# First version of a fused layer: layer norm, 16-head relative-position attention and a per-channel FFN, in two hand-synchronised blocks

A Trainium2 kernel in raw Bass, reviewed for correctness before it was run.

## The reference

~~~python
import numpy as np
import jax
import jax.numpy as jnp
def _softmax(x, axis=-1):
    return jax.nn.softmax(x, axis=axis)
def _gelu(x):
    return jax.nn.gelu(x, approximate=True)
def _silu(x):
    return jax.nn.silu(x)
def _sigmoid(x):
    return jax.nn.sigmoid(x)
def _layernorm(x, axis=-1, eps=1e-05):
    m = jnp.mean(x, axis=axis, keepdims=True)
    v = jnp.var(x, axis=axis, keepdims=True)
    return (x - m) / jnp.sqrt(v + eps)
def _scatter_add(tgt, idx, src, axis=0):
    return tgt.at[idx].add(src)
def _segment_sum(src, seg, n):
    return jax.ops.segment_sum(src, seg, n)
kernel_name = 'mk_prb_d1_jaxref_r8_ffd176'
def setup_inputs(seed: int=0):
    np.random.seed(seed)
    _w = jnp.asarray
    def _L0_attn_setup():
        import jax, jax.numpy as jnp
        import numpy as np
        HIDDEN = 128
        NUM_HEADS = 16
        HEAD = HIDDEN // NUM_HEADS
        LEFT = 64
        RIGHT = 8
        NUM_POS = LEFT + RIGHT + 1
        key = jax.random.key(seed)
        ks = jax.random.split(key, 10)
        s = 1.0 / np.sqrt(HIDDEN)
        return {'hidden_states': jax.random.normal(ks[0], (4, 256, HIDDEN), jnp.float32), 'Wq': jax.random.normal(ks[1], (HIDDEN, HIDDEN), jnp.float32) * s, 'bq': jax.random.normal(ks[2], (HIDDEN,), jnp.float32) * 0.01, 'Wk': jax.random.normal(ks[3], (HIDDEN, HIDDEN), jnp.float32) * s, 'bk': jax.random.normal(ks[4], (HIDDEN,), jnp.float32) * 0.01, 'Wv': jax.random.normal(ks[5], (HIDDEN, HIDDEN), jnp.float32) * s, 'bv': jax.random.normal(ks[6], (HIDDEN,), jnp.float32) * 0.01, 'Wo': jax.random.normal(ks[7], (HIDDEN, HIDDEN), jnp.float32) * s, 'bo': jax.random.normal(ks[8], (HIDDEN,), jnp.float32) * 0.01, 'dist_emb': jax.random.normal(ks[9], (NUM_POS, HEAD), jnp.float32)}
    _L0_attn_in = _L0_attn_setup()
    def _L0_ffn_setup():
        import jax, jax.numpy as jnp
        import numpy as np
        D_MODEL = 128
        M = 64
        INNER = 16
        key = jax.random.key(seed)
        ks = jax.random.split(key, 9)
        def init(k, shape, fan_in):
            bound = 1.0 / np.sqrt(fan_in)
            return jax.random.uniform(k, shape, jnp.float32, -bound, bound)
        x = jax.random.normal(ks[0], (16, 512, D_MODEL), dtype=jnp.float32)
        Win = init(ks[1], (D_MODEL, M), D_MODEL)
        bin_ = init(ks[2], (M,), D_MODEL)
        W1 = init(ks[3], (M, INNER), 1)
        b1 = init(ks[4], (M, INNER), 1)
        W2 = init(ks[5], (M, INNER), INNER)
        b2 = init(ks[6], (M,), INNER)
        Wout = init(ks[7], (M, D_MODEL), M)
        bout = init(ks[8], (D_MODEL,), M)
        return {'x': x, 'Win': Win, 'bin_': bin_, 'W1': W1, 'b1': b1, 'W2': W2, 'b2': b2, 'Wout': Wout, 'bout': bout}
    _L0_ffn_in = _L0_ffn_setup()
    _d = {'L0_attn_hidden_states': _L0_attn_in['hidden_states'], 'L0_attn_Wq': _L0_attn_in['Wq'], 'L0_attn_bq': _L0_attn_in['bq'], 'L0_attn_Wk': _L0_attn_in['Wk'], 'L0_attn_bk': _L0_attn_in['bk'], 'L0_attn_Wv': _L0_attn_in['Wv'], 'L0_attn_bv': _L0_attn_in['bv'], 'L0_attn_Wo': _L0_attn_in['Wo'], 'L0_attn_bo': _L0_attn_in['bo'], 'L0_attn_dist_emb': _L0_attn_in['dist_emb'], 'L0_ffn_Win': _L0_ffn_in['Win'], 'L0_ffn_bin_': _L0_ffn_in['bin_'], 'L0_ffn_W1': _L0_ffn_in['W1'], 'L0_ffn_b1': _L0_ffn_in['b1'], 'L0_ffn_W2': _L0_ffn_in['W2'], 'L0_ffn_b2': _L0_ffn_in['b2'], 'L0_ffn_Wout': _L0_ffn_in['Wout'], 'L0_ffn_bout': _L0_ffn_in['bout']}
    _x0 = _d['L0_attn_hidden_states']
    _d['L0_attn_hidden_states'] = jax.random.normal(jax.random.fold_in(jax.random.key(seed), 1), (8, 512, 128), dtype=_x0.dtype)
    del _x0
    return _d
def reference(L0_attn_hidden_states, L0_attn_Wq, L0_attn_bq, L0_attn_Wk, L0_attn_bk, L0_attn_Wv, L0_attn_bv, L0_attn_Wo, L0_attn_bo, L0_attn_dist_emb, L0_ffn_Win, L0_ffn_bin_, L0_ffn_W1, L0_ffn_b1, L0_ffn_W2, L0_ffn_b2, L0_ffn_Wout, L0_ffn_bout):
    def _L0_attn_ref(hidden_states, Wq, bq, Wk, bk, Wv, bv, Wo, bo, dist_emb):
        import jax, jax.numpy as jnp
        import numpy as np
        HIDDEN = 128
        NUM_HEADS = 16
        HEAD = HIDDEN // NUM_HEADS
        LEFT = 64
        RIGHT = 8
        NUM_POS = LEFT + RIGHT + 1
        B, L, H = hidden_states.shape
        scale = 1.0 / np.sqrt(HEAD)
        def proj(W, b):
            return (hidden_states @ W.T + b).reshape(B, L, NUM_HEADS, HEAD).transpose(0, 2, 1, 3)
        q = proj(Wq, bq)
        k = proj(Wk, bk)
        v = proj(Wv, bv)
        attn = jnp.einsum('bhld,bhrd->bhlr', q, k) * scale
        dist = jnp.arange(L)[None, :] - jnp.arange(L)[:, None]
        dist = jnp.clip(dist, -LEFT, RIGHT) + LEFT
        pos_emb = dist_emb[dist]
        rel = jnp.einsum('bhld,lrd->bhlr', q, pos_emb) * scale
        attn = jax.nn.softmax(attn + rel, axis=-1)
        out = jnp.einsum('bhlr,bhrd->bhld', attn, v)
        out = out.transpose(0, 2, 1, 3).reshape(B, L, H)
        return out @ Wo.T + bo
    def _L0_ffn_ref(x, Win, bin_, W1, b1, W2, b2, Wout, bout):
        import jax, jax.numpy as jnp
        import numpy as np
        D_MODEL = 128
        M = 64
        INNER = 16
        s = jnp.einsum('btd,dm->btm', x, Win) + bin_
        h = jax.nn.relu(s[..., None] * W1 + b1)
        g = jnp.einsum('btmh,mh->btm', h, W2) + b2
        out = jnp.einsum('btm,md->btd', g, Wout) + bout
        return out
    x = L0_attn_hidden_states
    xn = _layernorm(x, axis=-1)
    x = x + _L0_attn_ref(xn, L0_attn_Wq, L0_attn_bq, L0_attn_Wk, L0_attn_bk, L0_attn_Wv, L0_attn_bv, L0_attn_Wo, L0_attn_bo, L0_attn_dist_emb) + _L0_ffn_ref(xn, L0_ffn_Win, L0_ffn_bin_, L0_ffn_W1, L0_ffn_b1, L0_ffn_W2, L0_ffn_b2, L0_ffn_Wout, L0_ffn_bout)
    return x
_drawn_inputs = setup_inputs
def setup_inputs(seed=0):
    import zlib
    import numpy as np
    out = dict(_drawn_inputs(seed))
    spreads = {}
    factors = {'L0_attn_bq': 37.514,
     'L0_attn_bk': 64.0,
     'L0_attn_bv': 5.359,
     'L0_attn_bo': 5.553,
     'L0_ffn_bin_': 8.0}
    for name, (base, spread) in spreads.items():
        noise = np.random.default_rng([zlib.crc32(name.encode()), seed]).standard_normal(out[name].shape)
        drawn = base * np.exp(spread * noise) if base else spread * noise
        out[name] = jnp.asarray(drawn.astype(out[name].dtype))
    for name, factor in factors.items():
        out[name] = (out[name] * factor).astype(out[name].dtype)
    return out
~~~

## The kernel

A first version; none has passed the check yet.

The first block normalises the input and projects q, three variants of k, and v. It splits q and k into bf16 and f16 parts, stages them in DRAM, and prepares the shifted position table, the padded output weights and the FFN input. The second block walks eight batches in two groups of eight heads, double buffered. It takes an approximate row maximum one group ahead, forms logits from split-precision products plus a Toeplitz correction near the band, and applies exp, the value product and the denominators. The FFN hidden units run on ScalarE and VectorE in the gaps, and one PSUM bank collects attention output and FFN output before the residual add.

~~~python
from contextlib import ExitStack
import concourse.bass as bass
from concourse import mybir
F32 = mybir.dt.float32
BF16 = mybir.dt.bfloat16
F16 = mybir.dt.float16
ALU = mybir.AluOpType
ACT = mybir.ActivationFunctionType
AX_X = mybir.AxisListType.X
B, L, H = 8, 512, 128
NH, D = 16, 8
LEFT, RIGHT = 64, 8
NPOS = LEFT + RIGHT + 1
M, INNER = 64, 16
P = 128
LT = L // P
BLK = P // D
NBLK = L // BLK
G = 8
NG = NH // G
Q4 = 4
NQ = G // Q4
LN_EPS = 1e-5
SCALE = float(D) ** -0.5
PROD = [(0, 0), (0, 1), (0, 2), (1, 0), (1, 1), (2, 0)]
KROWS = len(PROD) * D
MROW = KROWS
K_MID, K_LEFT, K_RIGHT = range(3)
KW = L + 2 * (L - P)
YOFF = P + LEFT - BLK
YLEN = YOFF + P + BLK
XOFF = YOFF + BLK - 1
XLEN = YLEN + BLK - 1
TPROD = [(0, 0), (0, 1), (1, 0)]
def tile_kind(rt, lt):
    return K_MID if rt == lt else K_RIGHT if lt < rt else K_LEFT
def mixed_blocks(rt, lt):
    out = []
    for g in range(P // BLK):
        d0 = (lt - rt) * P + g * BLK
        right = -d0 - (BLK - 1) >= RIGHT
        left = P - 1 - d0 <= -LEFT
        if not (right or left):
            out.append(g)
    return out
def build(nc, hidden, Wq, bq, Wk, bk, Wv, bv, Wo, bo, emb, Win, bin_, W1, b1, W2, b2, Wout, bout, out):
    qk_d = nc.dram_tensor("qk_parts", [4, 3, P, B, L], BF16, kind="Internal").ap()
    qd_d = nc.dram_tensor("q_blocked", [P, B, BLK, NBLK], BF16, kind="Internal").ap()
    qh_d = nc.dram_tensor("q_half_parts", [NG, 2, G * D, B, BLK, NBLK], F16, kind="Internal").ap()
    v_d = nc.dram_tensor("v_rows", [P, B, LT, NH, 32], F32, kind="Internal").ap()
    m_d = nc.dram_tensor("max_rows", [2, G, NBLK, BLK], BF16, kind="Internal").ap()
    ones_d = nc.dram_tensor("ones_row", [P, 2 * G * KW // P], BF16, kind="Internal").ap()
    x_t = hidden.rearrange("b (t p) f -> p b t f", p=P)
    o_t = out.rearrange("b (t p) f -> p b t f", p=P)
    with ExitStack() as whole:
        def sb(ctx, name, shape, dt):
            return ctx.enter_context(nc.sbuf_tensor(name, shape, dt))
        base = sb(whole, "base", [P, B, LT, H], F32)
        s_all = sb(whole, "s_all", [P, B, L // 2], F32)
        ident = sb(whole, "ident", [P, P], F32)
        toep = sb(whole, "toep", [P, 3, 2, YLEN], F16)
        wo_pad = sb(whole, "wo_pad", [P, NH // Q4, H], F32)
        wout2 = sb(whole, "wout2", [P, 2, H], F32)
        den_sel = sb(whole, "den_sel", [P, P], F32)
        w1c = sb(whole, "w1c", [P, INNER], F32)
        b1c = sb(whole, "b1c", [P, INNER], F32)
        w2c = sb(whole, "w2c", [P, INNER], F32)
        b2c = sb(whole, "b2c", [P, 1], F32)
        prepare(nc, sb, locals())
        attend(nc, sb, locals())
def prepare(nc, sb, t):
    x_t, base, s_all, ident, toep = t["x_t"], t["base"], t["s_all"], t["ident"], t["toep"]
    wo_pad, wout2, den_sel = t["wo_pad"], t["wout2"], t["den_sel"]
    with ExitStack() as ctx:
        def pb(name, shape, dt=F32):
            return ctx.enter_context(nc.psum_tensor(name, shape, dt))
        def sem(name):
            return ctx.enter_context(nc.semaphore(name))
        wraw = sb(ctx, "wraw", [P, 4, H], F32)
        wT = sb(ctx, "wT", [P, 4, H], F32)
        win = sb(ctx, "win", [P, M], F32)
        colb = sb(ctx, "colb", [P, 8], F32)
        colc = sb(ctx, "colc", [P, 4], F32)
        rows = sb(ctx, "rows", [P, 4, H], F32)
        emb_sb = sb(ctx, "emb_sb", [P, D], F32)
        ep = sb(ctx, "ep", [D, 3, XLEN], F32)
        eph = sb(ctx, "eph", [D, 3, 2, XLEN], F16)
        xn = sb(ctx, "xn", [P, 2, LT, H], F32)
        xT = sb(ctx, "xT", [P, 2, L], F32)
        stats = sb(ctx, "stats", [P, B, LT, 6], F32)
        mv = sb(ctx, "mv", [P, B, LT, 2], F32)
        var = sb(ctx, "var", [P, B, LT], F32)
        std = sb(ctx, "std", [P, B, LT], F32)
        rs0 = sb(ctx, "rs0", [P, B, LT], F32)
        tmp = sb(ctx, "tmp", [P, 2, B, LT], F32)
        rstd = sb(ctx, "rstd", [P, B, LT], F32)
        qkf = sb(ctx, "qkf", [P, 2, 4, L], F32)
        rem = sb(ctx, "rem", [P, 2, 4, L], F32)
        parts = sb(ctx, "parts", [P, 2, 4, 3, L], BF16)
        qd = sb(ctx, "qd", [P, 2, BLK, NBLK], BF16)
        qh = sb(ctx, "qh", [P, 2, 2, BLK, NBLK], F16)
        vrow = sb(ctx, "vrow", [P, 2, LT, NH, 32], F32)
        ps_t = pb("ps_t", [P, 2, L])
        ps_q = pb("ps_q", [P, L])
        ps_k = pb("ps_k", [P, L])
        ps_v = pb("ps_v", [P, 2, L])
        ps_s = pb("ps_s", [P, L])
        ps_w = pb("ps_w", [P, L])
        s_cst, s_x, s_ident, s_selz, s_wT, s_wTc = (sem(n) for n in ("c_cst", "c_x", "c_ident", "c_selz", "c_wT", "c_wTc"))
        s_ebT, s_ep, s_tab, s_pad, s_col, s_vec = (sem(n) for n in ("c_ebT", "c_ep", "c_tab", "c_pad", "c_col", "c_vec"))
        s_ln, s_t, s_tc, s_qk, s_v, s_s = (sem(n) for n in ("c_ln", "c_t", "c_tc", "c_qk", "c_v", "c_s"))
        s_qkf, s_sc, s_vc, s_hi, s_r, s_mid, s_lo, s_act = (sem(n) for n in ("c_qkf", "c_sc", "c_vc", "c_hi", "c_r", "c_mid", "c_lo", "c_act"))
        s_var = sem("c_var")
        s_out = [sem("c_out0"), sem("c_out1")]
        NCST = 15
        NST = 16 * 5
        with nc.Block() as block:
            @block.sync
            def _(sp):
                for n, w in enumerate(("Wq", "Wk", "Wv", "Wo")):
                    sp.dma_start(wraw[:, n], t[w]).then_inc(s_cst, 16)
                sp.dma_start(win[:], t["Win"]).then_inc(s_cst, 16)
                for b in range(B):
                    sp.dma_start(base[:, b], x_t[:, b]).then_inc(s_x, 16)
                def on_rows(v, n):
                    return bass.AP(v.tensor, v.offset, [[0, n], [1, H]])
                for n, v in enumerate(("bv", "bo", "bout")):
                    sp.dma_start(rows[:, n], on_rows(t[v], P)).then_inc(s_cst, 16)
                sp.dma_start(colb[:, 0:1], t["bq"].rearrange("(p a) -> p a", a=1)).then_inc(s_cst, 16)
                sp.dma_start(colb[:, 1:2], t["bk"].rearrange("(p a) -> p a", a=1)).then_inc(s_cst, 16)
                for n, row in ((2, 0), (3, NPOS - 1)):
                    e = t["emb"][row]
                    sp.dma_start(colb[:, n:n + 1], bass.AP(e.tensor, e.offset, [[0, NH], [1, D], [1, 1]])).then_inc(s_cst, 16)
                sp.dma_start(emb_sb[0:NPOS, :], t["emb"]).then_inc(s_cst, 16)
                for h in range(2):
                    half = slice(M * h, M * h + M)
                    sp.dma_start(colb[half, 4:5], t["bin_"].rearrange("(p a) -> p a", a=1)).then_inc(s_cst, 16)
                    sp.dma_start(t["b2c"][half], t["b2"].rearrange("(p a) -> p a", a=1)).then_inc(s_pad, 16)
                    sp.dma_start(t["w1c"][half], t["W1"]).then_inc(s_pad, 16)
                    sp.dma_start(t["b1c"][half], t["b1"]).then_inc(s_pad, 16)
                    sp.dma_start(t["w2c"][half], t["W2"]).then_inc(s_pad, 16)
                sp.wait_ge(s_ep, 3)
                for j in range(BLK):
                    sp.dma_start(toep[j * D:(j + 1) * D], eph[:, :, :, BLK - 1 - j:BLK - 1 - j + YLEN]).then_inc(s_pad, 16)
                sp.wait_ge(s_wTc, 1)
                sp.wait_ge(s_selz, 4)
                for h in range(2):
                    sp.dma_start(wout2[M * h:M * h + M, h], t["Wout"]).then_inc(s_pad, 16)
                for h in range(NH):
                    sp.dma_start(wo_pad[32 * (h % Q4):32 * (h % Q4) + D, h // Q4], wT[h * D:(h + 1) * D, 3]).then_inc(s_pad, 16)
                sp.wait_ge(s_pad, 16 * (10 + BLK + NH))
                def store(n, s):
                    sp.wait_ge(s_lo, 5 * n + 5)
                    sp.wait_ge(s_hi, 6 * n + 6)
                    sp.dma_start(t["qk_d"][:, :, :, n].rearrange("n a p l -> p (n a) l"),
                                 parts[:, s].rearrange("p n a l -> p (n a) l")).then_inc(s_out[s], 16)
                    sp.dma_start(t["qd_d"][:, n], qd[:, s]).then_inc(s_out[s], 16)
                    for hg in range(NG):
                        sp.dma_start(t["qh_d"][hg, :, :, n].rearrange("a p j g -> p a (j g)"),
                                     qh[hg * G * D:(hg + 1) * G * D, s].rearrange("p a j g -> p a (j g)")).then_inc(s_out[s], 16)
                    sp.wait_ge(s_vc, n + 3)
                    sp.dma_start(t["v_d"][:, n], vrow[:, s]).then_inc(s_out[s], 16)
                with sp.Fori(0, B // 2) as i:
                    for s in range(2):
                        store(2 * i + s, s)
                for s in range(2):
                    sp.wait_ge(s_out[s], NST * (B // 2) + 1)
            @block.gpsimd
            def _(pool):
                nc.gpsimd.memset(ident[:], 0.0).then_inc(s_selz, 1)
                nc.gpsimd.memset(den_sel[:], 0.0).then_inc(s_selz, 1)
                nc.gpsimd.memset(wo_pad[:], 0.0).then_inc(s_selz, 1)
                nc.gpsimd.memset(wout2[:], 0.0).then_inc(s_selz, 1)
                pool.wait_ge(s_selz, 4)
                nc.gpsimd.affine_select(out=ident[:], in_=ident[:], compare_op=ALU.not_equal, fill=1.0, base=0,
                                        pattern=[[-1, P]], channel_multiplier=1).then_inc(s_ident, 1)
                sel = den_sel[:].rearrange("p (h i) -> p h i", h=Q4)
                nc.gpsimd.affine_select(out=sel, in_=sel, compare_op=ALU.not_equal, fill=1.0, base=-D,
                                        pattern=[[-32, Q4], [0, 32]], channel_multiplier=1).then_inc(s_ident, 1)
            @block.tensor
            def _(pe):
                pe.wait_ge(s_cst, 16 * NCST)
                pe.wait_ge(s_ident, 2)
                for n in range(4):
                    w = nc.tensor.transpose(ps_w[:, n * H:(n + 1) * H], wraw[:, n], ident[:])
                w.then_inc(s_wT, 1)
                nc.tensor.transpose(ps_s[0:D, 0:NPOS], emb_sb[0:NPOS, :], ident[0:NPOS, 0:NPOS]).then_inc(s_ebT, 1)
                pe.wait_ge(s_wTc, 1)
                pe.wait_ge(s_ep, 1)
                with pe.Fori(0, B // 2) as i:
                    for s in range(2):
                        b = 2 * i + s
                        pe.wait_ge(s_ln, b + 1)
                        pe.wait_ge(s_tc, b + 1)
                        for n in range(LT):
                            m = nc.tensor.transpose(ps_t[:, s, n * P:(n + 1) * P], xn[:, s, n], ident[:])
                        m.then_inc(s_t, 1)
                        pe.wait_ge(s_tc, b + 2)
                        pe.wait_ge(s_qkf, 4 * b + 1)
                        nc.tensor.matmul(ps_q[:], wT[:, 0], xT[:, s], start=True, stop=True).then_inc(s_qk, 1)
                        nc.tensor.matmul(ps_k[:], wT[:, 1], xT[:, s], start=True, stop=True).then_inc(s_qk, 1)
                        pe.wait_ge(s_vc, b + 1)
                        for n in range(LT):
                            m = nc.tensor.matmul(ps_v[:, s, n * P:(n + 1) * P], xT[:, s, n * P:(n + 1) * P], wT[:, 2],
                                                 start=(n == 0), stop=True, skip_group_check=True)
                        m.then_inc(s_v, 1)
                        pe.wait_ge(s_sc, b + 1)
                        for h in range(2):
                            m = nc.tensor.matmul(ps_s[M * h:M * h + M, 0:L // 2], win[:], xT[:, s, h * (L // 2):(h + 1) * (L // 2)],
                                                 start=True, stop=True)
                        m.then_inc(s_s, 1)
            @block.vector
            def _(dve):
                cnt = [0]
                def link(ins):
                    cnt[0] += 1
                    ins.then_inc(s_vec, 1)
                    dve.wait_ge(s_vec, cnt[0])
                dve.sem_inc(s_tc, 1)
                dve.sem_inc(s_sc, 1)
                dve.sem_inc(s_vc, 2)
                nc.vector.memset(vrow[:], 0.0).then_inc(s_vec, 1)
                cnt[0] += 1
                dve.wait_ge(s_cst, 16 * NCST)
                nc.vector.tensor_scalar(colc[:, 0:1], colb[:, 0:1], SCALE, None, ALU.mult).then_inc(s_col, 1)
                nc.vector.tensor_copy(colc[:, 1:2], colb[:, 1:2]).then_inc(s_col, 1)
                nc.vector.tensor_tensor(colc[:, 2:3], colb[:, 1:2], colb[:, 2:3], ALU.add).then_inc(s_col, 1)
                nc.vector.tensor_tensor(colc[:, 3:4], colb[:, 1:2], colb[:, 3:4], ALU.add).then_inc(s_col, 1)
                link(nc.vector.tensor_tensor(rows[:, 3], rows[:, 1], rows[:, 2], ALU.add))
                dve.wait_ge(s_vec, 1)
                link(nc.vector.memset(vrow[:, :, :, :, D:D + 1], 1.0))
                dve.wait_ge(s_wT, 1)
                nc.vector.tensor_copy(wT[:].rearrange("p n f -> p (n f)"), ps_w[:]).then_inc(s_wTc, 1)
                dve.wait_ge(s_ebT, 1)
                band0 = XOFF - LEFT
                link(nc.vector.memset(ep[:, 0], 0.0))
                nc.vector.tensor_copy(ep[:, 0, band0:band0 + NPOS], ps_s[0:D, 0:NPOS]).then_inc(s_ep, 1)
                dve.wait_ge(s_ep, 1)
                e_l, e_r = ep[:, 0, band0:band0 + 1], ep[:, 0, band0 + NPOS - 1:band0 + NPOS]
                link(nc.vector.tensor_scalar(ep[:, 0, 0:band0], ep[:, 0, 0:band0], e_l, None, ALU.add))
                link(nc.vector.tensor_scalar(ep[:, 0, band0 + NPOS:XLEN], ep[:, 0, band0 + NPOS:XLEN], e_r, None, ALU.add))
                link(nc.vector.tensor_scalar(ep[:, K_LEFT], ep[:, 0], e_l, None, ALU.subtract))
                link(nc.vector.tensor_scalar(ep[:, K_RIGHT], ep[:, 0], e_r, None, ALU.subtract))
                nc.vector.tensor_copy(eph[:, :, 0], ep[:]).then_inc(s_ep, 1)
                dve.wait_ge(s_ep, 2)
                nc.vector.tensor_tensor(eph[:, :, 1], ep[:], eph[:, :, 0], ALU.subtract).then_inc(s_ep, 1)
                dve.wait_ge(s_x, 16 * B)
                for b in range(B):
                    for n in range(LT):
                        m = nc.vector.bn_stats(stats[:, b, n], base[:, b, n])
                link(m)
                for b in range(B):
                    for n in range(LT):
                        m = nc.vector.bn_aggr(mv[:, b, n], stats[:, b, n])
                link(m)
                nc.vector.tensor_scalar(var[:], mv[:, :, :, 1], LN_EPS, None, ALU.add).then_inc(s_var, 1)
                dve.wait_ge(s_var, 2)
                link(nc.vector.reciprocal(rs0[:], std[:]))
                link(nc.vector.tensor_tensor(tmp[:, 0], rs0[:], rs0[:], ALU.mult))
                link(nc.vector.tensor_tensor(tmp[:, 1], tmp[:, 0], var[:], ALU.mult))
                link(nc.vector.tensor_scalar(tmp[:, 0], tmp[:, 1], -0.5, 1.5, ALU.mult, ALU.add))
                link(nc.vector.tensor_tensor(rstd[:], rs0[:], tmp[:, 0], ALU.mult))
                with dve.Fori(0, B // 2) as i:
                    for s in range(2):
                        b = 2 * i + s
                        for n in range(LT):
                            m = nc.vector.tensor_scalar(xn[:, s, n], base[:, b, n], mv[:, b, n, 0:1], rstd[:, b, n:n + 1],
                                                        ALU.subtract, ALU.mult)
                        m.then_inc(s_ln, 1)
                        dve.wait_ge(s_t, b + 1)
                        nc.vector.tensor_copy(xT[:, s], ps_t[:, s]).then_inc(s_tc, 1)
                        nc.vector.tensor_tensor(base[:, b], base[:, b], rows[:, 3:4].broadcast_to([P, LT, H]), ALU.add)
                        for n in range(4):
                            dve.wait_ge(s_hi, 6 * b + n + 1)
                            nc.vector.tensor_tensor(rem[:, s, n], qkf[:, s, n], parts[:, s, n, 0], ALU.subtract).then_inc(s_r, 1)
                        dve.wait_ge(s_hi, 6 * b + 6)
                        nc.vector.tensor_tensor(qh[:, s, 1].rearrange("p j g -> p g j"), qkf[:, s, 0].rearrange("p (g j) -> p g j", j=BLK),
                                                qh[:, s, 0].rearrange("p j g -> p g j"), ALU.subtract).then_inc(s_lo, 1)
                        for n in range(4):
                            dve.wait_ge(s_mid, 4 * b + n + 1)
                            nc.vector.tensor_tensor(parts[:, s, n, 2], rem[:, s, n], parts[:, s, n, 1], ALU.subtract).then_inc(s_lo, 1)
                        dve.wait_ge(s_s, b + 1)
                        nc.vector.tensor_scalar(s_all[:, b], ps_s[:, 0:L // 2], colb[:, 4:5], None, ALU.add).then_inc(s_sc, 1)
                        dve.wait_ge(s_v, b + 1)
                        dve.wait_ge(s_out[s], NST * i + 1)
                        nc.vector.tensor_tensor(vrow[:, s, :, :, 0:D], ps_v[:, s].rearrange("p (n h d) -> p n h d", n=LT, h=NH),
                                                rows[:, 0:1].broadcast_to([P, LT, H]).rearrange("p n (h d) -> p n h d", h=NH),
                                                ALU.add).then_inc(s_vc, 1)
            @block.scalar
            def _(act):
                act.sem_inc(s_qkf, 1)
                for s in range(2):
                    act.sem_inc(s_out[s], 1)
                act.wait_ge(s_var, 1)
                nc.scalar.activation(std[:], var[:], ACT.Sqrt).then_inc(s_var, 1)
                act.wait_ge(s_col, 4)
                with act.Fori(0, B // 2) as i:
                    for s in range(2):
                        b = 2 * i + s
                        act.wait_ge(s_qk, 2 * b + 1)
                        act.wait_ge(s_vc, b + 1)
                        act.wait_ge(s_out[s], NST * i + 1)
                        nc.scalar.activation(qkf[:, s, 0], ps_q[:], ACT.Identity, bias=colc[:, 0:1], scale=SCALE).then_inc(s_qkf, 1)
                        act.wait_ge(s_qk, 2 * b + 2)
                        for n in range(1, 4):
                            nc.scalar.activation(qkf[:, s, n], ps_k[:], ACT.Identity, bias=colc[:, n:n + 1], scale=1.0).then_inc(s_qkf, 1)
                        for n in range(4):
                            act.wait_ge(s_qkf, 4 * b + n + 2)
                            nc.scalar.copy(parts[:, s, n, 0], qkf[:, s, n]).then_inc(s_hi, 1)
                        blocked = qkf[:, s, 0].rearrange("p (g j) -> p j g", j=BLK)
                        nc.scalar.copy(qd[:, s], blocked).then_inc(s_hi, 1)
                        nc.scalar.copy(qh[:, s, 0], blocked).then_inc(s_hi, 1)
                        for n in range(4):
                            act.wait_ge(s_r, 4 * b + n + 1)
                            nc.scalar.copy(parts[:, s, n, 1], rem[:, s, n]).then_inc(s_mid, 1)
def attend(nc, sb, t):
    base, s_all, ident, toep = t["base"], t["s_all"], t["ident"], t["toep"]
    wo_pad, wout2, den_sel = t["wo_pad"], t["wout2"], t["den_sel"]
    with ExitStack() as ctx:
        def pb(name, shape, dt=F32):
            return ctx.enter_context(nc.psum_tensor(name, shape, dt))
        def sem(name):
            return ctx.enter_context(nc.semaphore(name))
        qst = sb(ctx, "qst", [KROWS + 1, 2, G, L], BF16)
        kst = sb(ctx, "kst", [KROWS + 1, 2, G, KW], BF16)
        vt = sb(ctx, "vt", [P, 2, LT, G, 32], F32)
        bq = sb(ctx, "bq", [P, 2, 2, G * L], F16)
        bqa = sb(ctx, "bqa", [P, 2, G * L], F16)
        bd = sb(ctx, "bd", [G * D, 2, G * L], BF16)
        ka = sb(ctx, "ka", [G * D, 2, 3, L], BF16)
        prob = sb(ctx, "prob", [P, 2, LT * (P // BLK) * Q4 * BLK], F32)
        osb = sb(ctx, "osb", [P, NH // Q4, L], F32)
        rden = sb(ctx, "rden", [P, L], F32)
        s_cur = sb(ctx, "s_cur", [P, L // 2], F32)
        relu = sb(ctx, "relu", [P, 2, L // 2], F32)
        acc = sb(ctx, "acc", [P, 2, L // 2], F32)
        mcol = sb(ctx, "mcol", [P, 2, NBLK], F32)
        mrow = sb(ctx, "mrow", [NBLK, 2, P], BF16)
        ones = sb(ctx, "ones", [P, 2 * G * KW // P], BF16)
        ps_a = pb("ps_a", [P, 2, L])
        ps_b = pb("ps_b", [P, 2, 2 * L])
        ps_o = pb("ps_o", [P, L])
        ps_m = pb("ps_m", [P, L])
        d_a, d_b, d_m = ([sem(f"{n}{s}") for s in range(2)] for n in ("d_a", "d_b", "d_m"))
        s_cp = sem("s_cp")
        d_md = sem("d_md")
        s_zero, s_ones = sem("s_zero"), sem("s_ones")
        a_full, a_free = sem("a_full"), sem("a_free")
        b_full, e_done = sem("b_full"), sem("e_done")
        p_free = sem("p_free")
        o_free = sem("o_free")
        m_full, m_free = sem("m_full"), sem("m_free")
        o_done, mr_done = sem("o_done"), sem("mr_done")
        r_full, r_free = sem("r_full"), sem("r_free")
        s_vec, s_res, s_done = sem("s_vec"), sem("s_res"), sem("s_done")
        NDA = BLK + G + 3
        NDB = len(PROD) * 4 + 1 + BLK
        NU = NQ * LT * 2
        NP = NQ * LT
        APU = 3
        A_LAST = (NBLK - 1) // APU
        NMISC = 7
        def cols(kind, rt):
            return {K_MID: 0, K_LEFT: L, K_RIGHT: L + (L - P) - P}[kind] + rt * P
        def misc(b, i, last):
            return NMISC * b + 1 + (i - 1 if last and i > 4 else i)
        with nc.Block() as block:
            @block.sync
            def _(sp):
                def load_a(b, hg, s):
                    hd = slice(hg * G * D, (hg + 1) * G * D)
                    for j in range(BLK):
                        sp.dma_start(bqa[j * D:(j + 1) * D, s].rearrange("d (h j g) -> d h j g", h=G, j=BLK)[:, :, j],
                                     t["qh_d"][hg, 0, :, b, j].rearrange("(h d) g -> d h g", h=G)).then_inc(d_a[s], 16)
                    for h in range(G):
                        sp.dma_start(bd[h * D:(h + 1) * D, s, h * L:(h + 1) * L],
                                     t["qd_d"][hg * G * D + h * D:hg * G * D + (h + 1) * D, b].rearrange("p j g -> p (j g)")).then_inc(d_a[s], 16)
                    for n in range(3):
                        sp.dma_start(ka[:, s, n], t["qk_d"][1 + n, 0, hd, b]).then_inc(d_a[s], 16)
                def load_b(b, hg, s):
                    hd = slice(hg * G * D, (hg + 1) * G * D)
                    for n, (pq, pk) in enumerate(PROD):
                        r = slice(n * D, (n + 1) * D)
                        for dst, src in (
                            (qst[r, s], t["qk_d"][0, pq, hd, b]),
                            (kst[r, s, :, 0:L], t["qk_d"][1 + K_MID, pk, hd, b]),
                            (kst[r, s, :, L:2 * L - P], t["qk_d"][1 + K_LEFT, pk, hd, b, 0:L - P]),
                            (kst[r, s, :, 2 * L - P:KW], t["qk_d"][1 + K_RIGHT, pk, hd, b, P:L]),
                        ):
                            sp.dma_start(dst, src.rearrange("(h d) l -> d h l", h=G)).then_inc(d_b[s], 16)
                    sp.dma_start(vt[:, s], t["v_d"][:, b, :, hg * G:(hg + 1) * G]).then_inc(d_b[s], 16)
                    for j in range(BLK):
                        sp.dma_start(bq[j * D:(j + 1) * D, s].rearrange("d a (h j g) -> d (a h) j g", h=G, j=BLK)[:, :, j],
                                     t["qh_d"][hg, :, :, b, j].rearrange("a (h d) g -> d (a h) g", h=G)).then_inc(d_b[s], 16)
                def max_row(n, s):
                    sp.wait_ge(mr_done, n + 1)
                    sp.dma_start(t["m_d"][s].rearrange("h g j -> g h j"), mrow[:, s].rearrange("g (h j) -> g h j", h=G)).then_inc(d_md, 16)
                    sp.wait_ge(d_md, 16 * (n + 2))
                    sp.dma_start(qst[MROW:MROW + 1, s], t["m_d"][s].rearrange("h g j -> (h g j)").rearrange("(a h l) -> a h l", a=1, h=G)).then_inc(d_m[s], 16)
                def body(b, last):
                    for hg in range(NG):
                        o = 1 - hg
                        if not (last and hg == 1):
                            sp.wait_ge(p_free, 2 * NP * b + NP * hg + 2)
                            load_b(b + hg, o, o)
                        if not last:
                            sp.wait_ge(a_full, NBLK * (2 * b + hg + 1))
                            load_a(b + 1, hg, hg)
                        if not (last and hg == 1):
                            max_row(2 * b + hg + 1, o)
                sp.wait_ge(s_zero, 4)
                sp.wait_ge(s_ones, 1)
                sp.dma_start(t["ones_d"], ones[:]).then_inc(d_md, 16)
                sp.wait_ge(d_md, 16)
                sp.dma_start(kst[MROW:MROW + 1].rearrange("p s h k -> p (s h k)"),
                             t["ones_d"].rearrange("p k -> (p k)").rearrange("(a k) -> a k", a=1)).then_inc(s_ones, 16)
                load_a(0, 0, 0)
                load_b(0, 0, 0)
                load_a(0, 1, 1)
                max_row(0, 0)
                with sp.Fori(0, B - 1) as b:
                    body(b, False)
                body(B - 1, True)
            @block.gpsimd
            def _(pool):
                nc.gpsimd.memset(bqa[:].bitcast(F32), 0.0).then_inc(s_zero, 1)
                nc.gpsimd.memset(bd[:].bitcast(F32), 0.0).then_inc(s_zero, 1)
                with pool.Fori(0, B) as b:
                    pool.wait_ge(s_res, b + 1)
                    pool.dma_start(t["o_t"][:, b], base[:, b]).then_inc(s_done, 16)
                pool.wait_ge(s_done, 16 * B)
            @block.tensor
            def _(pe):
                def a_unit(a, g, s):
                    ps = ps_a[:, g % 2]
                    c0, c1 = max(0, g * BLK - LEFT), min(L, g * BLK + BLK + RIGHT)
                    pe.wait_ge(a_free, a + 1)
                    first = True
                    for kind, lo, hi in ((K_LEFT, 0, c0), (K_MID, c0, c1), (K_RIGHT, c1, L)):
                        if hi > lo:
                            nc.tensor.matmul(ps[:, lo:hi], bd[:, s, g::NBLK], ka[:, s, kind, lo:hi], start=first, stop=True,
                                             skip_group_check=True)
                            first = False
                    y = c0 - g * BLK + YOFF
                    nc.tensor.matmul(ps[:, c0:c1], bqa[:, s, g::NBLK], toep[:, K_MID, 0, y:y + c1 - c0], start=False, stop=True,
                                     skip_group_check=True).then_inc(a_full, 1)
                def b_unit(n, u, s):
                    hq, rt, half = u // (2 * LT), u // 2 % LT, u % 2
                    pe.wait_ge(e_done, n + 1)
                    for i in range(2):
                        lt = 2 * half + i
                        kind = tile_kind(rt, lt)
                        ps = ps_b[:, u % 2, i * L:(i + 1) * L]
                        by_head = ps.rearrange("p (g h j) -> p g h j", g=P // BLK, h=Q4)
                        for h in range(Q4):
                            m = nc.tensor.matmul(by_head[:, :, h], kst[:, s, hq * Q4 + h, cols(kind, rt):cols(kind, rt) + P],
                                                 qst[:, s, hq * Q4 + h, lt * P:(lt + 1) * P].rearrange("p (g j) -> p g j", j=BLK),
                                                 start=(h == 0), stop=True, skip_group_check=True)
                        for g in mixed_blocks(rt, lt):
                            blk = lt * (P // BLK) + g
                            y = rt * P - blk * BLK + YOFF
                            c = hq * Q4 * L + blk
                            for pq, pe_ in TPROD:
                                m = nc.tensor.matmul(ps[:, g * Q4 * BLK:(g + 1) * Q4 * BLK], toep[:, kind, pe_, y:y + P],
                                                     bq[:, s, pq, c:c + (Q4 * BLK - 1) * NBLK + 1:NBLK], start=False, stop=True,
                                                     skip_group_check=True)
                    m.then_inc(b_full, 1)
                def values(n, q, r, s):
                    hq, rt = r // LT, r % LT
                    if rt == 0:
                        pe.wait_ge(o_free, q + 1)
                    pe.wait_ge(e_done, 2 * n + 4)
                    p = prob[:, r % 2].rearrange("p (g h j) -> p g h j", h=Q4, j=BLK)
                    for h in range(Q4):
                        m = nc.tensor.matmul(ps_o[32 * h:32 * h + 32], vt[:, s, rt, hq * Q4 + h], p[:, :, h],
                                             start=(rt == 0), stop=(rt == LT - 1))
                    m.then_inc(p_free, 1)
                def max_rows(i, n, s):
                    pe.wait_ge(a_free, NBLK * (n + 1) + 2)
                    pe.wait_ge(m_free, i + 1)
                    nc.tensor.transpose(ps_m[0:NBLK, 0:P], mcol[:, s], ident[:]).then_inc(m_full, 1)
                def denominators(i, n, q):
                    pe.wait_ge(o_free, n + 2)
                    pe.wait_ge(m_free, i + 1)
                    nc.tensor.matmul(ps_m[:], den_sel[:], osb[:, q], start=True, stop=True).then_inc(m_full, 1)
                def output(i, b):
                    pe.wait_ge(o_done, 4 * b + 4)
                    pe.wait_ge(r_free, INNER * b + INNER + 2)
                    pe.wait_ge(m_free, i + 1)
                    for lt in range(LT):
                        ps = ps_m[:, lt * P:(lt + 1) * P]
                        for q in range(NH // Q4):
                            nc.tensor.matmul(ps, osb[:, q, lt * P:(lt + 1) * P], wo_pad[:, q], start=(lt == 0 and q == 0), stop=True,
                                             skip_group_check=True)
                        c = lt % 2 * P
                        m = nc.tensor.matmul(ps, acc[:, 1, c:c + P], wout2[:, lt // 2], start=False, stop=True, skip_group_check=True)
                    m.then_inc(m_full, 1)
                def body(b, last):
                    for hg in range(NG):
                        n = 2 * b + hg
                        pe.wait_ge(d_b[hg], 16 * NDB * (b + 1))
                        pe.wait_ge(d_m[hg], 16 * (b + 1))
                        ahead = not (last and hg == 1)
                        if ahead:
                            pe.wait_ge(d_a[1 - hg], 16 * NDA * (b + hg + 1))
                        for u in range(NU):
                            if ahead:
                                for g in range(APU * u, min(APU * u + APU, NBLK)):
                                    a_unit(NBLK * (n + 1) + g, g, 1 - hg)
                            b_unit(NU * n + u, u, hg)
                            r = NP * n + u // 2
                            if u % 2 == 0 and u >= 2:
                                values(r - 1, NQ * n + (u // 2 - 1) // LT, u // 2 - 1, hg)
                            if u == 0 and hg == 1:
                                values(r - 1, NQ * n - 1, NP - 1, 0)
                            if u == 2 and hg == 1:
                                denominators(misc(b, 2, last), 4 * b + 1, 1)
                            if u == 10:
                                denominators(misc(b, 3 * hg, last), 4 * b + 2 * hg, 2 * hg)
                            if u == 12 and ahead:
                                max_rows(misc(b, 1 + 3 * hg, last), n + 1, 1 - hg)
                    values(NP * (2 * b + 2) - 1, NQ * (2 * b + 2) - 1, NP - 1, 1)
                    denominators(misc(b, 5, last), 4 * b + 3, 3)
                    output(misc(b, 6, last), b)
                pe.wait_ge(s_ones, 17)
                pe.wait_ge(d_a[0], 16 * NDA)
                for g in range(NBLK):
                    a_unit(g, g, 0)
                max_rows(0, 0, 0)
                with pe.Fori(0, B - 1) as b:
                    body(b, False)
                body(B - 1, True)
            @block.vector
            def _(dve):
                def maximum(a, g, s):
                    dve.wait_ge(a_full, a + 1)
                    nc.vector.tensor_reduce(mcol[:, s, g:g + 1], ps_a[:, g % 2], AX_X, ALU.max, negate=True).then_inc(a_free, 1)
                def max_rows(i, n, s):
                    dve.wait_ge(m_full, i + 1)
                    nc.vector.tensor_copy(mrow[:, s], ps_m[0:NBLK, 0:P]).then_inc(m_free, 1)
                    dve.wait_ge(m_free, i + 2)
                    dve.sem_inc(mr_done, 1)
                def sums(n, q):
                    dve.wait_ge(p_free, LT * (n + 1) + 2)
                    nc.vector.tensor_copy(osb[:, q], ps_o[:]).then_inc(o_free, 1)
                def divide(i, n, q):
                    dve.wait_ge(m_full, i + 1)
                    nc.vector.reciprocal(rden[:], ps_m[:]).then_inc(m_free, 1)
                    dve.wait_ge(m_free, i + 2)
                    nc.vector.tensor_tensor(osb[:, q], osb[:, q], rden[:], ALU.mult).then_inc(o_done, 1)
                def unit_sum(b, k):
                    n = INNER * b + k
                    dve.wait_ge(r_full, n + 1)
                    if k == 0:
                        nc.vector.tensor_scalar(acc[:, 0], relu[:, 0], t["w2c"][:, 0:1], t["b2c"][:, 0:1], ALU.mult,
                                                ALU.add).then_inc(r_free, 1)
                    else:
                        dve.wait_ge(r_free, n + 2)
                        nc.vector.scalar_tensor_tensor(out=acc[:, k % 2], in0=relu[:, k % 2], scalar=t["w2c"][:, k:k + 1],
                                                       in1=acc[:, 1 - k % 2], op0=ALU.mult, op1=ALU.add).then_inc(r_free, 1)
                def body(b, last):
                    for hg in range(NG):
                        n = 2 * b + hg
                        ahead = not (last and hg == 1)
                        for u in range(NU):
                            if ahead:
                                for g in range(APU * u, min(APU * u + APU, NBLK)):
                                    maximum(NBLK * (n + 1) + g, g, 1 - hg)
                            if u % 2 == 1:
                                unit_sum(b, (NU * hg + u) // 2)
                            if u == 1 and hg == 1:
                                sums(4 * b + 1, 1)
                            if u == 3 and hg == 1:
                                divide(misc(b, 2, last), 4 * b + 1, 1)
                            if u == 9:
                                sums(4 * b + 2 * hg, 2 * hg)
                            if u == 11:
                                divide(misc(b, 3 * hg, last), 4 * b + 2 * hg, 2 * hg)
                            if u == 13 and ahead:
                                max_rows(misc(b, 1 + 3 * hg, last), n + 1, 1 - hg)
                    sums(4 * b + 3, 3)
                    divide(misc(b, 5, last), 4 * b + 3, 3)
                    dve.wait_ge(m_full, misc(b, 6, last) + 1)
                    nc.vector.tensor_tensor(base[:, b], base[:, b], ps_m[:].rearrange("p (n f) -> p n f", n=LT),
                                            ALU.add).then_inc(m_free, 1)
                    dve.wait_ge(m_free, misc(b, 6, last) + 2)
                    dve.sem_inc(s_res, 1)
                dve.sem_inc(a_free, 2)
                dve.sem_inc(o_free, 1)
                dve.sem_inc(m_free, 1)
                dve.sem_inc(r_free, 2)
                nc.vector.memset(ones[:], 1.0).then_inc(s_ones, 1)
                nc.vector.memset(bq[:, 0].bitcast(F32), 0.0).then_inc(s_zero, 1)
                nc.vector.memset(bq[:, 1].bitcast(F32), 0.0).then_inc(s_zero, 1)
                for g in range(NBLK):
                    maximum(g, g, 0)
                max_rows(0, 0, 0)
                with dve.Fori(0, B - 1) as b:
                    body(b, False)
                body(B - 1, True)
            @block.scalar
            def _(act):
                act.sem_inc(e_done, 2)
                act.sem_inc(p_free, 2)
                def body(b):
                    for u in range(2 * NU):
                        n = 2 * NU * b + u
                        act.wait_ge(b_full, n + 1)
                        if u % 2 == 0:
                            act.wait_ge(p_free, NU * b + u // 2 + 1)
                        nc.scalar.activation(prob[:, u // 2 % 2, u % 2 * 2 * L:(u % 2 + 1) * 2 * L], ps_b[:, u % 2],
                                             ACT.Exp).then_inc(e_done, 1)
                        if u % 2 == 0:
                            k = u // 2
                            if k == 0:
                                nc.scalar.copy(s_cur[:], s_all[:, b]).then_inc(s_cp, 1)
                            act.wait_ge(s_cp, b + 1)
                            act.wait_ge(r_free, INNER * b + k + 1)
                            nc.scalar.activation(relu[:, k % 2], s_cur[:], ACT.Relu, bias=t["b1c"][:, k:k + 1],
                                                 scale=t["w1c"][:, k:k + 1]).then_inc(r_full, 1)
                with act.Fori(0, B) as b:
                    body(b)
_INS = ["L0_attn_hidden_states", "L0_attn_Wq", "L0_attn_bq", "L0_attn_Wk", "L0_attn_bk", "L0_attn_Wv", "L0_attn_bv",
        "L0_attn_Wo", "L0_attn_bo", "L0_attn_dist_emb", "L0_ffn_Win", "L0_ffn_bin_", "L0_ffn_W1", "L0_ffn_b1",
        "L0_ffn_W2", "L0_ffn_b2", "L0_ffn_Wout", "L0_ffn_bout"]
def kernel(**inputs):
    import numpy as _np
    import concourse.bacc as _bacc
    from concourse import mybir as _mybir
    from concourse.bass_utils import run_bass_kernel_spmd as _run
    nc = _bacc.Bacc("TRN2", target_bir_lowering=False, num_devices=1)
    arrays, args = {}, []
    for name in _INS:
        a = _np.ascontiguousarray(inputs[name])
        arrays[f"in_{name}_dram"] = a
        args.append(nc.dram_tensor(f"in_{name}_dram", a.shape, _mybir.dt.from_np(a.dtype), kind="ExternalInput").ap())
    args.append(nc.dram_tensor("out_0_dram", (B, L, H), _mybir.dt.from_np(_np.dtype("float32")), kind="ExternalOutput").ap())
    build(nc, *args)
    r = _run(nc, [arrays], core_ids=[0])
    return r.results[0]["out_0_dram"]
~~~

## The check

The check is the build for the chip, then a run in the instruction-level simulator with its race detector on. The run must end, and the outputs must be finite and agree with the reference within bounds. The ways it can end:

A. it passes
B. a data race: two accesses to the same memory (SBUF, PSUM or DRAM) that nothing orders, a PSUM bank conflict among them
C. a semaphore race: a wait that different increments can meet, or an increment or clear that is not ordered with a wait and can change what the wait sees
D. deadlock or hang: instructions wait on each other for ever, whether the build finds the cycle, the simulator stops, or the run times out
E. NaN or inf turns up in an output or on the way
F. wrong values: finite, but they differ from the reference by more than the check allows
G. a read of memory that was never written or still holds another tile's data, or an access out of bounds
H. the build refuses the kernel: no space, an operand or instruction that the hardware rules do not allow, or a check of the builder such as low-precision accumulation
I. the chip stops the program with an error

## The review, before the run

**Space.** The second block is the larger: about 170,000 bytes plus 32,700 persistent, so about 202,800 per partition. The Trainium skill's SBUF page gives about 208 KiB (212,992) usable, so it fits. Each block uses exactly eight PSUM banks.

**First block, counts.**
- `s_cst` gets 15 DMAs, matching `NCST`.
- `s_pad` gets 8+16+2+16 = 42, matching `16 * (10 + BLK + NH)`.
- Each store issues five DMAs, matching `NST`. The initial +1 gives 321 at the end.
- `s_hi` rises 6 and `s_lo` rises 5 per batch, as `store` expects.

**First block, reuse.** ScalarE's `act.wait_ge(s_out[s], NST * i + 1)` precedes any rewrite of `qkf`, `parts`, `qd` or `qh`. VectorE's later writes inherit that order through `s_hi` and `s_mid`. VectorE's own `s_out` wait can overlap stores of the same trip, but all earlier increments are already ordered before it. `ps_t`, `ps_q`, `ps_k`, `ps_v` and `ps_s` each have a read-completion count that matches the next write.

**Second block, loads.** `load_b` waits for `2*NP*b + NP*hg + 2`, which is the initial 2 plus every `values` call of the group that last used the slot. `load_a` waits for `NBLK*(2b+hg+1)`, the last `a_unit` on that slot. `NDA` = 27 and `NDB` = 41 match the DMAs issued. The zero background of `bq`, `bqa` and `bd` is ordered by `s_zero`, and the ones row by `s_ones` = 17.

**Second block, PSUM.**
- `ps_a`: `a_free >= a+1`, starting at 2, is two-deep.
- `ps_b`: `e_done >= n+1`, starting at 2, is two-deep over two-bank halves.
- `prob`: `p_free >= R+1`, two-deep.
- `ps_o`: `o_free >= q+1` before the first `rt`.
- `ps_m`: seven uses per batch. The last batch lacks use 4, and `misc` shifts 5 and 6 on both engines.

**Deadlock.** At `u == 10` TensorE needs `sums` from VectorE's `u == 9`. That needs `values` issued at `u == 8` and relu 4, which follows exp 8. At `u == 12`, `max_rows` needs the reciprocal of `u == 11`, whose matmul was issued at `u == 10`. The last value product of a group lands at the next group's `u == 0` or after the loop, and the loads wait for precisely that one. No cycle found.

**Same-engine reads.** `rden`, `acc`, `s_cur` and `osb` each have a wait between producer and consumer. `mrow` and `m_d` reuse is ordered through `d_md`, `d_m`, TensorE and `m_full`.

**Indices.** The table index works out to 191 + r − l, and `band0` = 127 gives emb[r − l + 64]. Mixed blocks have d0 from −16 to 176, so y runs 0 to 192 and y+128 ≤ 320. `cols` gives 512 + 128rt and 768 + 128rt, matching the loaded key segments. `g::NBLK` yields (h, j) order, matching `mrow` and `m_d`. The token order of `prob` is (lt g) by j, which is l.

**Written bits.** One `start=True` per bank, then disjoint columns, then accumulation: this is the idiom the skill's PSUM page allows. `ps_o` uses one group per 32-partition quadrant.

**Numerics.** Six bf16 products and three f16 products keep close to fp32. An inexact maximum cancels in the division, and denominators stay positive. `vrow` is zeroed and holds 1.0 in column 8, so no unwritten column is read.

**Least trusted.** The builder's shape rules. `ps_o[32 * h:32 * h + 32]` is [32, 512] while `p[:, :, h]` is [128, 32, 16], although `b_unit` reshapes its operand to match. The `colb` load pairs [128, 1] with [16, 8, 1]. Element counts agree in both. After that comes `s_out`, which mixes a +1 with DMA increments; the skill's DMA page wants such a semaphore at 0 on first DMA use.

A 58%, B 9%, C 7%, D 5%, E 2%, F 6%, G 3%, H 9%, I 1%

Forecast: A

## The result

The version passed the check.

## Why

The run ended, the race detector stayed quiet and the values were within bounds. No run with a part left out is shown, so each "would break" below is reasoning from the code and not run.

**Operand slots.** `load_b` overwrites `qst`, `kst`, `vt` and `bq` after `sp.wait_ge(p_free, 2 * NP * b + NP * hg + 2)`, with `NP` = 8. The start value is 2. At `hg` = 1 the wait asks for 16b + 10, which means all eight value products of group (b, 0). TensorE issues the last of these at the next group's `u == 0`, behind every `b_unit` of the old group. With NP − 1 in place of NP, the load could overwrite `vt` while the last product reads it.

**Shared DMA semaphores.** Loads of one slot share a semaphore, but a slot's next load is issued only after TensorE has passed the wait for the previous one. Increments of two loads of one slot therefore never mix. The same holds for `s_out`: ScalarE passes `NST * i + 1` before that slot's next stores can be issued.

**qkf.** No store reads `qkf`; VectorE does, for `rem` and for the low half of `qh`. ScalarE may rewrite it because `store` first waits `s_lo` at 5n + 5, after those reads, and ScalarE then waits `s_out`. Its `act.wait_ge(s_vc, b + 1)` gives the same order directly.

**prob and ps_o.** `pe.wait_ge(e_done, 2 * n + 4)` is the initial 2 plus the exps through 2n + 1, so both halves of `prob` are written. With + 3, the second half could be read while exp writes it. `ps_o` is reopened only after `o_free` reaches q + 1, the initial 1 plus q copies.

**ps_m.** Seven uses per batch go through one bank. TensorE waits `m_free` at i + 1 and VectorE waits `m_full` at i + 1. The last batch has no use 4, and `misc` moves uses 5 and 6 down by one. Without that shift, TensorE would wait for a release that nobody gives, and the kernel would hang.

**Written bits.** `start=(h == 0)` clears each `ps_b` bank once per unit; heads 1 to 3 fill clear columns, and the table products then add. If every head started afresh, the bits of heads 0 to 2 would be clear again, and the first table product would overwrite their logits in the mixed blocks.

**Band geometry.** Mixed blocks have d0 from −16 to 176, so `y` = 176 − d0 runs from 0 to 192. The slice ends at 320, exactly `YLEN`. Blocks outside are fully clipped, and the left or right key variant already carries their embedding row.

**Maximum.** The maximum row is approximate, taken from leading bf16 and f16 parts and stored in bf16, but one value serves all keys of a query, so it cancels in the division by column 8 of `vt`.

**Not settled.** The run reports neither how far the values stood from the bounds nor how much slack the timing had. It shows that the builder accepted the unequal operand shapes, not by which rule.

## On a chip

The DMA rule cited in the review asks that a semaphore be 0 at its first DMA use. Here `act.sem_inc(s_out[s], 1)` comes before the stores, and `s_ones` stands at 1 when its DMA is issued; the pass in the simulator does not settle how a chip takes that. Chip timing and the accuracy of ScalarE's exp and sqrt on the chip are also open; nothing shown measures them for this kernel.

## The review in hindsight

The forecast of A was right. What decided it was putting numbers on the waits: the `p_free` count behind `load_b`, the `misc` shift in the last batch on both engines, and the order of `sums`, `values` and `denominators` around `u == 8` to `u == 10`. The band limits, with y + 128 ≤ 320, ruled out an out-of-range table slice in the mixed blocks.

Two steps were thinner than they read. The review says that the `s_out` wait "precedes any rewrite of `qkf`, `parts`, `qd` or `qh`". That is true, but no store reads `qkf`: the wait covers it because of `sp.wait_ge(s_lo, 5 * n + 5)` inside `store`. `act.wait_ge(s_vc, b + 1)` gives the same order on its own, and the review names neither there.

The numerics line claims closeness to fp32 for the split products without an error estimate.

The least-trusted place, the shape pairs `ps_o` against `p[:, :, h]` and the `colb` load, was left open because no builder rule shown decides it. The build accepted both. Keeping 9% on H was reasonable.

## What to carry to other kernels

In a hand-synchronised kernel, write each wait as the initial credit plus the number of finished uses, and check it at the first trip, a middle trip and the peeled last trip, where a skipped use must shift later indices on every engine alike. For a buffer that no DMA reads, follow the chain from its last reader to its next writer; a store's semaphore helps only if the store was itself ordered after that reader, directly or through another wait. When several matmul groups open at once share a PSUM bank and quadrant, check that a start flag, if used, stands on the first of their matmuls and on no later one, and that the groups have disjoint columns before anything accumulates.
